# A change to a kernel

A Trainium2 kernel in raw Bass. Each change is traced through the code before it is run; then its result is given, and at the end why.

## The inputs

From the reference program:

~~~python
kernel_name = 'mk_early_fusion_d1_tok_img768_r4_623f56'
~~~

The reference program's inputs, by name, type and shape:

~~~text
x: float32 [32, 3, 112, 112]
txt: float32 [32, 32, 192]
L0_tok_pl_w: float32 [192, 3, 16, 16]
L0_tok_pl_b: float32 [192]
L0_tok_pl_dw: float32 [192, 1, 3, 3]
L0_tok_pl_pw: float32 [192, 192, 1, 1]
L0_tok_pl_pwb: float32 [192]
L0_tok_pg_w1: float32 [192, 768, 1, 1]
L0_tok_pg_b1: float32 [192]
L0_tok_pg_dw: float32 [192, 1, 3, 3]
L0_tok_pg_pw: float32 [192, 192, 1, 1]
L0_tok_pg_pwb: float32 [192]
L0_tok_pg_w2: float32 [192, 192, 1, 1]
L0_tok_pg_b2: float32 [192]
L0_tok_alpha: float32 [1, 192, 1, 1]
L0_tok_f1_dw: float32 [192, 1, 3, 3]
L0_tok_f1_pw: float32 [192, 192, 1, 1]
L0_tok_f1_pwb: float32 [192]
L0_tok_f2_dw: float32 [192, 1, 3, 3]
L0_tok_f2_pw: float32 [192, 192, 1, 1]
L0_tok_f2_pwb: float32 [192]
L0_tok_f3_dw: float32 [192, 1, 3, 3]
L0_tok_f3_pw: float32 [192, 192, 1, 1]
L0_tok_f3_pwb: float32 [192]
L0_tok_ln_g: float32 [192]
L0_tok_ln_b: float32 [192]
L0_tok_cls: float32 [1, 1, 192]
L0_attn_w_norm1: float32 [192]
L0_attn_W_in: float32 [384, 192]
L0_attn_W_gate: float32 [384, 192]
L0_attn_W_xproj: float32 [128, 384]
L0_attn_W_dt: float32 [384, 96]
L0_attn_b_dt: float32 [384]
L0_attn_A_log: float32 [384, 16]
L0_attn_D_skip: float32 [384]
L0_attn_W_out: float32 [192, 384]
L0_attn_w_ffn_norm: float32 [192]
L0_attn_W_up: float32 [512, 192]
L0_attn_W_gate_ffn: float32 [512, 192]
L0_attn_W_down: float32 [192, 512]
L0_ffn_ln1_g: float32 [192]
L0_ffn_ln1_b: float32 [192]
L0_ffn_in_proj_w: float32 [576, 192]
L0_ffn_in_proj_b: float32 [576]
L0_ffn_out_proj_w: float32 [192, 192]
L0_ffn_out_proj_b: float32 [192]
L0_ffn_ln2_g: float32 [192]
L0_ffn_ln2_b: float32 [192]
L0_ffn_router_w: float32 [8, 192]
L0_ffn_router_b: float32 [8]
L0_ffn_w1: float32 [8, 192, 768]
L0_ffn_b1: float32 [8, 768]
L0_ffn_w2: float32 [8, 768, 192]
L0_ffn_b2: float32 [8, 192]
~~~

## The kernel

This version passes the check below. Parts that the changes do not touch are left out, as marked.

~~~python
import itertools
from contextlib import ExitStack
import numpy as np
import concourse.bass as bass
from concourse import mybir
F32 = mybir.dt.float32
BF16 = mybir.dt.bfloat16
I32 = mybir.dt.int32
ALU = mybir.AluOpType
ACT = mybir.ActivationFunctionType
AX = mybir.AxisListType
B = 32
# ... lines 13 to 17 left out
S = 1 + PATCHES + TXT
# ... lines 19 to 23 left out
    def __init__(self, eng, sem, base=0):
        self.eng, self.sem, self.base, self.n = eng, sem, base, 0
# ... lines 26 to 78 left out
def tokenizer(nc, ctx, at, ps, H, vec, ident, eye, xcol, w_pl, w_pg, had, pw_mix, w96, vecs, pwb_row, lng_row, lnb_row, cls_row, txt):
    if True:
# ... lines 81 to 83 left out
        def sem(name):
            sems.append(ctx.enter_context(nc.semaphore(name)))
            return sems[-1]
# ... lines 87 to 144 left out
        def dw(eng, own, src, dst, tiles, c, col, done, given=None, read=None, tap=tap, parts=TAP_PARTS):
# ... lines 146 to 165 left out
            eng.sem_inc(done, 1)
        def tiles_before(w, k):
            return sum(0 <= w_ - k_ - 1 < CH for w_ in range(w + 1) for k_ in range(2) if (w_, k_) < (w, k))
# ... lines 169 to 298 left out
        def scalar(act, tail):
# ... lines 300 to 303 left out
            for k, row in enumerate((pwb_row, lng_row, lnb_row)):
                act.dma_start(rows[:, k, :], row.rearrange("(a c) -> a c", a=1).broadcast_to([TWO, D])).then_inc(s_rows, 16)
# ... lines 306 to 407 left out
        def vector(v, tail):
# ... lines 409 to 416 left out
            def take_rows(c):
                for n in range(c * FILLS, (c + 1) * FILLS):
                    v.wait_ge(s_f[2], n + 1)
                    v.tensor_tensor(T0[:, 2 * n:2 * n + 2, :], f3_bank[n % 2].rearrange("p (j c) -> p j c", j=2),
                                    rows[:, 0:1, :].broadcast_to([TWO, 2, D]), ALU.add).then_inc(s_t0, 1)
# ... lines 422 to 529 left out
N = G * S
ROUNDS = B // G
INNER = 384
NI = INNER // 128
STATE = 16
# ... lines 535 to 541 left out
def at_least(eng, sem, value):
    if not isinstance(value, int) or value > 0:
        eng.wait_ge(sem, value)
# ... lines 545 to 551 left out
def attention_front(nc, ctx, at, ps, H, vec, ident, w_qk, w_v, w_ao, w_r, rows_c, cst):
    def sb(name, shape, dt=F32):
        return nc.alloc_sbuf_tensor_at(name, shape, dt, offset=at[name])
    def sem(name):
        return ctx.enter_context(nc.semaphore(name))
# ... lines 557 to 568 left out
    def loads(sp):
        for dst, src in ((wqk, w_qk), (wv, w_v), (wao, w_ao), (wr, w_r), (cs, cst)):
            sp.dma_start(dst[:], src).then_inc(s_w, 16)
        sp.dma_start(bro[:], rows_c.rearrange("(a n) -> a n", a=1).broadcast_to([S, 2 * D + EXPERTS])).then_inc(s_w, 16)
# ... lines 573 to 604 left out
    def project(pe, name, m_, done):
        for k in range(2):
            mm = pe.matmul(ps[:, BANKS[name], 0:N], wqk[:, k, m_, :], x2T[:, k, :], start=k == 0, stop=k == 1)
        mm.then_inc(done, 1)
# ... lines 609 to 621 left out
            act.activation(x2T[:, k, :], ps[0:HD, place(f"RT{k}"), 0:N], ACT.Identity, bias=vec[0:HD, V_LN1_B + k:V_LN1_B + k + 1],
                           scale=vec[0:HD, V_LN1_G + k:V_LN1_G + k + 1]).then_inc(s_x2T, 1)
    def keep_queries(act, j, par, place):
        for m_ in range(3):
            act.wait_ge(s_q, j * 3 + (m_ + 1))
            act.activation(qT[:, par, m_, :], ps[:, place(f"Q{m_}"), 0:N], ACT.Identity, bias=qb[:, m_:m_ + 1],
                           scale=0.25).then_inc(s_qT, 1)
    def keep_keys(act, j, par, m_, place):
        act.wait_ge(s_k, j * 3 + (m_ + 1))
        for h in range(4):
            c = slice(32 * h, 32 * h + 32)
            a = act.activation(kB[c, par, m_, :, h, :], ps[c, place(f"K{m_}"), 0:N].rearrange("p (g s) -> p g s", g=G),
                               ACT.Identity, bias=vec[c, V_KB + m_:V_KB + m_ + 1])
        a.then_inc(s_kT, 1)
    bv = bro[:, 0:D].rearrange("p (a h d) -> p a h d", a=1, h=HEADS)
    def keep_values(v, j, par, place):
        for h in range(2):
            v.wait_ge(s_v, j * 2 + (h + 1))
            for c in range(2):
                n = v.tensor_tensor(V[:, par, 2 * h + c, :, 0:DH],
                                    ps[0:S, place(f"V{h}"), c * D:(c + 1) * D].rearrange("p (h d) -> p h d", h=HEADS),
                                    bv[:, 0], ALU.add)
            n.then_inc(s_V, 1)
    fr.mv, fr.r1, fr.r12, fr.nh, fr.wqk, fr.wv, fr.wao, fr.wr, fr.bro, fr.cs = mv, r1, r12, nh[:, 0, :], wqk, wv, wao, wr, bro, cs
    fr.kB, fr.V, fr.XS, fr.inc, fr.turned, fr.x2, fr.x2T, fr.qT = kB, V, XS, inc, turned, x2, x2T, qT
    fr.s_w, fr.s_cst, fr.s_x2, fr.s_tr, fr.s_x2T, fr.s_q, fr.s_k, fr.s_qT, fr.s_kT, fr.s_v, fr.s_V, fr.s_r1 = (
        s_w, s_cst, s_x2, s_tr, s_x2T, s_q, s_k, s_qT, s_kT, s_v, s_V, s_r1)
    fr.loads, fr.fills, fr.stats, fr.roots, fr.rows_in, fr.turn, fr.project, fr.values = loads, fills, stats, roots, rows_in, turn, project, values
    fr.scale_bias, fr.keep_rows, fr.keep_queries, fr.keep_keys, fr.keep_values, fr.place = (
        scale_bias, keep_rows, keep_queries, keep_keys, keep_values, lambda name: BANKS[name])
    return fr
def mamba(nc, ctx, block, at, ps, tok, fr, H, vec, ident, w_zg, w_x, w_dt, a_log, w_o, w_ug, w_dn, bc_d, xs):
    if True:
        def sb(name, shape, dt=F32):
            return nc.alloc_sbuf_tensor_at(name, shape, dt, offset=at[name])
        def sem(name):
            return ctx.enter_context(nc.semaphore(name))
        mv = sb("b_mv", [S, B, 2]); root = sb("b_root", [S, 2, B]); nb = sb("b_nb", [S, 2, B]); negm = sb("b_negm", [S, B])
        st = sb("b_st", [S, IM, 6]); r1, r12, nb1, nb12 = root[:, 0, :], root[:, 1, :], nb[:, 0, :], nb[:, 1, :]
        wzg = sb("wzg", [128, 3, INNER]); wx = sb("wx", [128, NI, 128]); wdt = sb("wdt", [HD, INNER])
        wo = sb("wo", [128, NI, D]); wug = sb("wug", [128, 3, FFN]); wdn = sb("wdn", [128, NF, D])
        A = sb("A", [128, NI, STATE])
        zero = sb("b_zero", [128, RW])
        s_w = sem("b_w"); s_wA = sem("b_wA"); s_wo = sem("b_wo"); s_wug = sem("b_wug"); s_cst = sem("b_cst"); s_zero = sem("b_zs"); s_zf = sem("b_zf")
        s_own = sem("b_own"); s_left = sem("b_left"); s_var = sem("b_var"); s_root = sem("b_roots"); s_nh = sem("b_nhs"); nh = sb("b_nh", [S, 2, IM])
        RING = 4
# ... lines 668 to 673 stand in the diff
        sg = sb("sg", [128, 2, N]); z = sb("z", [128, 2, NI * N]); dtin = sb("dtin", [HD, N])
        BCs = sb("BCs", [2 * STATE, N])
        rl = sb("rl", [128, NI, N]); ax = sb("ax", [128, NI, N]); u = sb("u", [128, NI, N]); lnw = sb("lnw", [128, NI, N])
        dt = sb("dt", [128, 2, NI, N]); dtz = sb("dtz", [128, 2, NI, N])
        BC = sb("BC", [128, STATE // GROUP, 2, GROUP, N]); CL = sb("CL", [128, GROUP, N]); Bx = sb("Bx", [128, RING, NI, N])
        hc = sb("hc", [128, LONG, NI, N]); skip = sb("skip", [128, NI, 128])
        y = sb("y", [128, NI * N]); x1 = sb("x1", [S, G, D]); hf = sb("hf", [S, G, D]); hfT = sb("hfT", [128, 2, N])
        th = sb("th", [128, 2, N]); av = sb("av", [128, NF, N])
        ss = sb("b_ss", [S, G]); ms = sb("b_ms", [S, G]); rr = sb("b_rr", [S, G])
        SIDE, SIDE0, BANK_A, BANK_S, BANK_Y = 2, 6, 0, 2, 4
        HALF = NI * N // 2
        s_A = sem("b_A"); s_A2 = sem("b_A2"); s_r1 = sem("b_r1s")
        s_hn = sem("b_hn"); s_tr = sem("b_tr"); s_hT = sem("b_hT"); s_gt = sem("b_gt"); s_zi = sem("b_zi")
        s_sg = sem("b_sg"); s_z = sem("b_z"); s_xp = sem("b_xp"); s_dtin = sem("b_dtin")
# ... lines 688 to 694 stand in the diff
        hs = ps[:, BANK_S:BANK_S + 2, :].rearrange("p a b -> p (a b)")[:, 0:NI * N]
# ... lines 696 to 701 stand in the diff
                      ("PT0", 0, s_hfT, 2, 1), ("PT1", 0, s_hfT, 2, 2), ("D0", 1, s_xd, 3, 1), ("D1", 1, s_xd, 3, 2),
                      ("D2", 1, s_xd, 3, 3), ("G0", 0, s_av, 4, 1), ("U0", 0, s_av, 4, 1),
                      ("G1", 0, s_av, 4, 2), ("U1", 0, s_av, 4, 2), ("G2", 0, s_av, 4, 3), ("U2", 0, s_av, 4, 3),
                      ("G3", 0, s_av, 4, 4), ("U3", 0, s_av, 4, 4), ("N0", 0, s_H, 2, 3), ("N1", 0, s_H, 2, 4)]
        PLACE = {t[0]: n for n, t in enumerate(SIDE_TILES)}
        def bank(name):
            return SIDE0 + PLACE[name] % SIDE
        WIDE = {f"{w_}{m}": BANK_Y + (2 * m + k) % 4 for m in range(FFN // 128) for k, w_ in enumerate("GU")}
        WIDE.update(N0=BANK_Y, N1=BANK_Y + 1)
        def is_last(p):
            return isinstance(p, int) and p == ROUNDS - 1
        def wide(name, p):
            return WIDE[name] if is_last(p) else bank(name)
        def program(engine, scan_first, step, pre, post, ending, side_first=False, done=(), late=lambda: None):
            def turn(i, par, s, last, has_post, has_pre):
                if not side_first:
                    step(i, par, s, last)
                if has_post and not (last and s >= 14):
                    post(i - 1, 1 - par, s, None if last else i + 1)
                if has_pre:
                    pre(i + 1, 1 - par, s, i - 1 if has_post else None)
                if side_first:
                    step(i, par, s, last)
            for s in range(STATE):
                if s not in done:
                    pre(0, 0, s, None)
            scan_first()
            for s in range(STATE):
                turn(0, 0, s, False, False, True)
            late()
            with engine.Fori(0, (ROUNDS - 2) // 2) as t:
                for par in (1, 0):
                    for s in range(STATE):
                        turn(t * 2 + (2 - par), par, s, False, True, True)
            last = ROUNDS - 1
            for s in range(STATE):
                turn(last, 1, s, True, True, False)
            ending(last)
        @block.sync
        def _(sp):
            def tail(point):
                if point == "stages over":
                    for dst, src in ((wzg, w_zg), (wx, w_x), (wdt, w_dt)):
                        sp.dma_start(dst[:], src).then_inc(s_w, 16)
                if point == "last sums":
                    sp.dma_start(A[:], a_log).then_inc(s_wA, 16)
                    for dst, src in ((wo, w_o), (wdn, w_dn)):
                        sp.dma_start(dst[:], src).then_inc(s_wo, 16)
            def fill(j):
                part = BUCKET_ROWS // ROUNDS
                sp.dma_start(xs[j * part:(j + 1) * part, :].rearrange("(n p) c -> p n c", p=128),
                             zero[:].rearrange("p (a c) -> p a c", a=1).broadcast_to([128, part // 128, RW])).then_inc(s_zf, 16)
            tok.sync(sp, tail)
            for j in range(ROUNDS):
                par = j % 2
                sp.wait_ge(s_BCs, j + 1)
                if j >= 2:
                    sp.wait_ge(s_bx, (j - 1) * STATE)
                sp.dma_start(bc_d[par], BCs[:]).then_inc(s_bd, 16)
                sp.wait_ge(s_bd, 16 * (j + 1))
                rows = bc_d[par].rearrange("(a k g s) n -> a g k s n", a=1, k=2, s=GROUP)
                def spread(g, k=slice(0, 2)):
                    dst = BC[:, g, k]
                    if k == slice(1, 2) and g == 3 and par == 1:
                        dst = CL[:].rearrange("p (k s) n -> p k s n", k=1)
                    sp.dma_start(dst, rows[:, g, k].broadcast_to([128, k.stop - k.start, GROUP, N])).then_inc(s_BC[g], 16)
# ... lines 768 to 773 stand in the diff
                spread(3, slice(1, 2))
# ... lines 775 to 780 stand in the diff
                spread(2, slice(0, 1))
                if j >= 1:
                    sp.wait_ge(s_bx, old + 16)
# ... lines 784 to 789 stand in the diff
                    sp.dma_start(wug[:], w_ug).then_inc(s_wug, 16)
                    sp.wait_ge(s_zero, 1)
                    sp.wait_ge(s_left, 4)
                    for s_ in tok.sems:
                        sp.sem_clear(s_)
                    fill(0)
            sp.wait_ge(s_dt, ROUNDS)
            fr.loads(sp)
            for g in range(STATE // GROUP):
                sp.wait_ge(s_BC[g], 16 * PARTS[g] * ROUNDS)
            sp.wait_ge(s_zf, 16 * ROUNDS)
        @block.tensor
        def _(pe):
            def free(name, mine, other):
                n = PLACE[name]
                side = SIDE_TILES[n][1]
                for back in range(1, len(SIDE_TILES) // SIDE + 1):
                    k = n - SIDE * back
                    _, kind, s_free, per, at = SIDE_TILES[k]
                    index = mine if kind == side else other
                    if index is None:
                        continue
                    if k < 0:
                        index = index - 1
                    if not isinstance(index, int) or index >= 0:
                        pe.wait_ge(s_free, index * per + at)
                    return
            def turn(src, names, done, mine, other):
                for k in range(2):
                    free(names[k], mine, other)
                    for q in range(G):
                        mm = pe.transpose(ps[:, bank(names[k]), q * S:(q + 1) * S], src[:, q, k * 64:k * 64 + 128], ident[0:S, 0:S])
                    mm.then_inc(done, 1)
            def pair(banks, w, x, m, done):
                c_ = slice(m * 128, (m + 1) * 128)
                for k in range(2):
                    pe.matmul(ps[:, banks[k], 0:N], w[:, k, c_], x[:, 0, :], start=True, stop=False)
                for k in range(2):
                    half = slice(64 * k, 64 * k + 64)
                    pe.matmul(ps[:, banks[k], 0:N], w[half, 2, c_], x[half, 1, :], start=False, stop=True).then_inc(done[k], 1)
            def step_size(name, m, j, other):
                free(name, j, other)
                pe.matmul(ps[:, bank(name), 0:N], wdt[:, m * 128:(m + 1) * 128], dtin[:], start=True, stop=True).then_inc(s_dtp, 1)
            def pre(j, par, s, other):
                if s == 2:
                    pe.wait_ge(s_hn, j + 1)
# ... lines 836 to 843 left out
                if s == 6:
                    pe.wait_ge(s_z, j * 3 + 3)
                    free("X", j, other)
                    for k in range(NI):
                        mm = pe.matmul(ps[:, bank("X"), 0:N], wx[:, k, :], z[:, par, k * N:(k + 1) * N],
                                       start=k == 0, stop=k == NI - 1)
# ... lines 850 to 856 left out
            def post(p, par, s, other):
                if s == 1:
                    pe.wait_ge(s_y, p + 1)
                    for h in range(2):
                        free(f"O{h}", p, other)
                        for q in range(2):
                            c = (2 * h + q) * S
                            for k in range(NI):
                                mm = pe.matmul(ps[0:S, bank(f"O{h}"), q * D:(q + 1) * D], y[:, k * N + c:k * N + c + S], wo[:, k, :],
                                               start=k == 0, stop=k == NI - 1)
                        mm.then_inc(s_o, 1)
                if s == 7:
                    pe.wait_ge(s_hf, p + 1)
                    if other is not None:
                        pe.wait_ge(s_dtin, other + 1)
                    turn(hf, ("PT0", "PT1"), s_tr2, p, other)
                if s in (10, 11, 12, 13):
                    m = s - 10
                    if m == 0:
                        pe.wait_ge(s_hfT, p * 2 + 2)
                    if not is_last(p):
                        free(f"U{m}", p, other)
                    elif m >= 2:
                        pe.wait_ge(s_av, p * 4 + (m - 1))
                    pair((wide(f"G{m}", p), wide(f"U{m}", p)), wug, hfT, m, (s_g, s_up))
                if s == 14:
                    pe.wait_ge(s_av, p * 4 + 4)
                    for h in range(2):
                        if not is_last(p):
                            free(f"N{h}", p, other)
                        for q in range(2):
                            c = (2 * h + q) * S
                            for k in range(NF):
                                mm = pe.matmul(ps[0:S, wide(f"N{h}", p), q * D:(q + 1) * D], av[:, k, c:c + S], wdn[:, k, :],
                                               start=k == 0, stop=k == NF - 1)
                        mm.then_inc(s_dn, 1)
            def first():
                pe.wait_ge(tok.s_t0, CH * IM // 4)
                pe.sem_inc(s_left, 1)
                pe.wait_ge(s_cst, 2)
            def add_y(i, par, s):
                if s == SKIP:
                    if isinstance(i, int) and i == 0:
                        pe.wait_ge(s_skip, 1)
                    for h, m, a, b in PIECES:
                        pe.matmul(ps[:, BANK_Y + h, a - h * HALF:b - h * HALF], skip[:, m, :], z[:, par, a:b], start=False, stop=False)
                pe.wait_ge(s_hc, i * STATE + (s + 1))
# ... lines 904 to 909 stand in the diff
            def step(i, par, s, last):
                add_y(i, par, s)
            def late():
                pe.wait_ge(s_wo, 32)
                pe.wait_ge(s_wug, 16)
            EARLY = (2, 3, 4)
            def tail(point):
                for s in {"first gates": (2, 3), "second gates": (4,)}[point]:
                    pre(0, 0, s, None)
            def ending(last):
                post(last - 1, 0, 14, None)
                post(last - 1, 0, 15, None)
                post(last, 1, 1, None)
                fr.turn(pe)
                post(last, 1, 7, None)
                post(last, 1, 10, None)
                post(last, 1, 11, None)
                pe.wait_ge(fr.s_w, 16 * 6)
                pe.wait_ge(fr.s_x2T, 2)
                fr.project(pe, "Q0", 0, fr.s_q)
                fr.project(pe, "Q1", 1, fr.s_q)
                fr.project(pe, "Q2", 2, fr.s_q)
                fr.project(pe, "K0", 3, fr.s_k)
                post(last, 1, 12, None)
                post(last, 1, 13, None)
                pe.wait_ge(fr.s_qT, 2)
                fr.project(pe, "K1", 4, fr.s_k)
                fr.project(pe, "K2", 5, fr.s_k)
                post(last, 1, 14, None)
                post(last, 1, 15, None)
                pe.wait_ge(fr.s_qT, 3)
                pe.wait_ge(fr.s_kT, 1)
                fr.values(pe)
            tok.tensor(pe, tail)
            program(pe, first, step, pre, post, ending, side_first=True, done=EARLY, late=late)
        @block.scalar
        def _(act):
            def keep_turned(dst, names, v_, done, kept, j):
                high = slice(64, 128)
                act.wait_ge(done, j * 2 + 1)
                act.activation(dst[:, 0, :], ps[:, bank(names[0]), 0:N], ACT.Identity, bias=0.0, scale=vec[:, v_:v_ + 1]).then_inc(kept, 1)
                act.wait_ge(done, j * 2 + 2)
                for rows in (high, slice(0, 64)):
                    a = act.activation(dst[rows, 1, :], ps[high, bank(names[1]), 0:N], ACT.Identity, bias=0.0, scale=vec[high, v_ + 1:v_ + 2])
                a.then_inc(kept, 1)
            def rows_of(j, q):
# ... lines 956 to 961 left out
            def logarithm(j):
                act.wait_ge(s_u, j + 1)
                act.activation(f2(lnw[:]), f2(u[:]), ACT.Ln, bias=1.0).then_inc(s_c1, 1)
            def pre(j, par, s, other):
# ... lines 966 to 980 left out
                if s == 6:
                    act.wait_ge(s_xp, j + 1)
                    at_least(act, s_bd, j * 16)
# ... lines 984 to 988 left out
                if s == 9:
                    softplus_in(j, 2)
                    act.wait_ge(s_xd, j * 3 + 3)
                    act.activation(f2(u[:]), f2(ax[:]), ACT.Exp, scale=-1.0).then_inc(s_u, 1)
# ... lines 993 to 1022 left out
            def decays(i, par, t):
                for h, parts in ((0, ((0, 0, G, 0), (1, 0, G // 2, N))), (1, ((1, G // 2, G, 0), (2, 0, G, N // 2)))):
                    at_least(act, s_scan, 2 * (i * STATE + t) + (h - 1))
                    if t % STATE == 0 and h == 0:
                        act.wait_ge(s_dt, i + t // STATE + 1)
                    for m, g0, g1, c in parts:
                        w = (g1 - g0) * S
                        a = act.activation(ps[:, BANK_A + h, c:c + w].rearrange("p (g t) -> p g t", t=S)[:, :, 1:S],
                                           dt[:, (par + t // STATE) % 2, m, g0 * S:g1 * S].rearrange("p (g t) -> p g t", t=S)[:, :, 1:S],
                                           ACT.Exp, scale=A[:, m, t % STATE:t % STATE + 1])
                    a.then_inc(s_ab, 1)
            def first():
                act.sem_inc(s_left, 1)
                act.wait_ge(s_A2, 1)
                act.activation(f2(A[:]), f2(A[:]), ACT.Exp).then_inc(s_A, 1)
                act.wait_ge(s_A, 1)
                act.activation(f2(A[:]), f2(A[:]), ACT.Copy, scale=-1.0).then_inc(s_A, 1)
# ... lines 1040 to 1043 left out
            def drain(p):
                act.wait_ge(s_ys, p * STATE + STATE)
                act.activation(y[:].rearrange("p (a n) -> p a n", a=2), ps[:, BANK_Y:BANK_Y + 2, 0:HALF], ACT.Copy).then_inc(s_y, 1)
            def step(i, par, s, last):
# ... lines 1048 to 1051 left out
                if s == 3 and isinstance(i, int) and i == 0:
                    act.wait_ge(s_bx, 1)
                    for m in range(NI):
                        a = act.activation(skip[:, m, :], ident[:], ACT.Copy, scale=vec[:, V_DSKIP + m:V_DSKIP + m + 1])
                    a.then_inc(s_skip, 1)
# ... lines 1057 to 1079 left out
            program(act, first, step, pre, post, ending, side_first=True, done=(1, 2, 3, 4), late=late)
        @block.vector
        def _(v):
# ... lines 1083 to 1085 left out
            def chunk_stats(c):
# ... lines 1087 to 1096 left out
                own.did(v.tensor_scalar(negm[:, a], mv[:, a, 0], -1.0, None, ALU.mult))
                own.need(own.n)
                v.sem_inc(s_var, 1)
            def pre(j, par, s, other):
                if s in (3, 4, 5):
                    m = s - 3
                    v.wait_ge(s_sg, j * 3 + (m + 1))
                    v.wait_ge(s_zi, j * 3 + (m + 1))
                    v.scalar_tensor_tensor(z[:, par, m * N:(m + 1) * N], sg[:, m % 2, :], 1.0, ps[:, bank(f"RI{m}"), 0:N],
                                           ALU.add, ALU.mult).then_inc(s_z, 1)
                if s == 10 and isinstance(j, int) and j == 0:
                    v.wait_ge(s_u, 1)
                    v.tensor_scalar(f2(ax[:]), f2(u[:]), 1.0, -1.0, ALU.add, ALU.add).then_inc(s_w1, 1)
                    v.wait_ge(s_w1, 1)
                    v.tensor_tensor(f2(ax[:]), f2(u[:]), f2(ax[:]), ALU.subtract).then_inc(s_sp, 1)
                    v.wait_ge(s_sp, 1)
                    v.tensor_tensor(f2(ax[:]), f2(ax[:]), f2(rl[:]), ALU.add).then_inc(s_sp, 1)
                    v.wait_ge(s_sp, 2)
                    v.wait_ge(s_c1, 1)
                    v.wait_ge(tok.s_sum, 8 * 2 * CH)
                    v.tensor_tensor(f2(dt[:, par]), f2(ax[:]), f2(lnw[:]), ALU.add).then_inc(s_dt, 1)
                    v.wait_ge(s_dt, 1)
                    v.tensor_tensor(f2(dtz[:, par]), f2(dt[:, par]), z[:, par, :], ALU.mult).then_inc(s_dtz, 1)
            def post(p, par, s, other):
                if s == 1:
                    v.wait_ge(s_xl, (p + 1) * G)
                    for h in range(2):
                        v.wait_ge(s_o, p * 2 + (h + 1))
                        v.tensor_tensor(x1[:, 2 * h:2 * h + 2, :], xl[:, par, 2 * h:2 * h + 2, :],
                                        ps[0:S, bank(f"O{h}"), 0:2 * D].rearrange("p (j c) -> p j c", j=2), ALU.add).then_inc(s_x1, 1)
                if s in (10, 11, 12, 13):
                    m = s - 10
                    v.wait_ge(s_th, p * 4 + (m + 1))
                    v.scalar_tensor_tensor(th[:, m % 2, :], th[:, m % 2, :], 1.0, ps[:, wide(f"G{m}", p), 0:N], ALU.add, ALU.mult).then_inc(s_tv, 1)
                    v.wait_ge(s_tv, p * 4 + (m + 1))
                    v.wait_ge(s_up, p * 4 + (m + 1))
                    v.scalar_tensor_tensor(av[:, m, :], th[:, m % 2, :], 0.5, ps[:, wide(f"U{m}", p), 0:N], ALU.mult, ALU.mult).then_inc(s_av, 1)
                if s in (14, 15):
                    h = s - 14
                    if h == 0:
                        v.wait_ge(s_add, p + 1)
                    v.wait_ge(s_dn, p * 2 + (h + 1))
                    v.tensor_tensor(H[:, bass.ds(p * G + 2 * h, 2), :], x1[:, 2 * h:2 * h + 2, :],
                                    ps[0:S, wide(f"N{h}", p), 0:2 * D].rearrange("p (j c) -> p j c", j=2), ALU.add).then_inc(s_H, 1)
            def scan(i, t):
                for h in range(2):
# ... lines 1143 to 1151 stand in the diff
                scan(0, 0)
# ... lines 1153 to 1162 stand in the diff
                if point == "last but one taps":
                    v.wait_ge(tok.s_cls, 32)
                    chunk_stats(0)
                    v.wait_ge(s_w, 48)
                    v.tensor_scalar(wzg[:, 1, :], wzg[:, 1, :], 0.5, None, ALU.mult)
                    v.tensor_scalar(wzg[64:128, 2, :], wzg[64:128, 2, :], 0.5, None, ALU.mult).then_inc(s_cst, 1)
                if point == "last wave":
                    v.wait_ge(tok.s_lr, CH - 1)
                    pre(0, 0, 3, None)
                if point == "last taps":
                    pre(0, 0, 4, None)
                if point == "last rows":
                    v.wait_ge(tok.s_t0, CH * IM // 4)
                    v.wait_ge(tok.s_lr, CH)
                    v.memset(ps[:, BANK_A:BANK_A + 2, :], 0.0).then_inc(s_cst, 1)
                    pre(0, 0, 5, None)
            tok.vector(v, tail)
            v.sem_inc(s_H, 2)
            v.wait_ge(s_wA, 16)
            v.tensor_scalar(f2(A[:]), f2(A[:]), 80.0, None, ALU.min).then_inc(s_A2, 1)
            for c in range(1, CH):
                chunk_stats(c)
            def ending(last):
                post(last - 1, 0, 14, None)
                post(last - 1, 0, 15, None)
                fr.stats(v, own, 0)
                post(last, 1, 1, None)
                v.wait_ge(fr.s_r1, 1)
                fr.rows_in(v, 0)
                v.wait_ge(s_H, 2 * ROUNDS)
                fr.stats(v, own, 1)
                post(last, 1, 10, None)
                post(last, 1, 11, None)
                v.wait_ge(fr.s_tr, 2)
                fr.rows_in(v, 1)
                post(last, 1, 12, None)
                post(last, 1, 13, None)
                post(last, 1, 14, None)
                post(last, 1, 15, None)
                v.wait_ge(s_H, 2 * ROUNDS + 2)
                fr.stats(v, own, 2)
                v.wait_ge(fr.s_w, 16 * 6)
                v.wait_ge(fr.s_cst, 4)
                fr.keep_values(v, 0, 0, fr.place)
            program(v, first, step, pre, post, ending, done=(3, 4, 5, 6))
        @block.gpsimd
        def _(g):
            def chunk_roots(c):
                a = slice(c * IM, (c + 1) * IM)
                g.wait_ge(s_var, c + 1)
                g.tensor_tensor(root[:, :, a], root[:, :, a], nh[:], ALU.pow).then_inc(s_root, 1)
                g.wait_ge(s_root, c + 1)
                g.tensor_tensor(nb[:, :, a], root[:, :, a], negm[:, a].rearrange("p (a b) -> p a b", a=1).broadcast_to([S, 2, IM]),
                                ALU.mult).then_inc(s_r1, 1)
            def pre(j, par, s, other):
                if s in (10, 11) and isinstance(j, int) and j == 0:
                    return
                if s == 10:
                    g.tensor_scalar(f2(ax[:]), f2(u[:]), 1.0, -1.0, ALU.add, ALU.add).then_inc(s_w1, 1)
                    g.wait_ge(s_w1, j + 1)
                    g.tensor_tensor(f2(ax[:]), f2(u[:]), f2(ax[:]), ALU.subtract).then_inc(s_sp, 1)
                    g.wait_ge(s_sp, j * 2 + 1)
                    g.tensor_tensor(f2(ax[:]), f2(ax[:]), f2(rl[:]), ALU.add).then_inc(s_sp, 1)
                if s == 11:
                    g.wait_ge(s_c1, j + 1)
                    g.wait_ge(s_sp, j * 2 + 2)
                    g.tensor_tensor(f2(dt[:, par]), f2(ax[:]), f2(lnw[:]), ALU.add).then_inc(s_dt, 1)
                    g.wait_ge(s_dt, j + 1)
                    g.tensor_tensor(f2(dtz[:, par]), f2(dt[:, par]), z[:, par, :], ALU.mult).then_inc(s_dtz, 1)
            def post(p, par, s, other):
                if s == 4:
                    g.wait_ge(s_ms, p + 1)
                    g.tensor_tensor(rr[:], ms[:], nh[:, 0, 0:G], ALU.pow).then_inc(s_rr, 1)
                if s == 6:
                    g.wait_ge(s_hf, p + 1)
                    for k in range(2):
                        n = g.tensor_tensor(x1[:, 2 * k:2 * k + 2, :], x1[:, 2 * k:2 * k + 2, :],
                                            H[:, bass.ds(p * G + 2 * k, 2), :], ALU.add)
                    n.then_inc(s_add, 1)
            def inputs(i, par, t):
                if t % GROUP == 0:
                    g.wait_ge(s_BC[t % STATE // GROUP], (i + t // STATE + 1) * 16 * PARTS[t % STATE // GROUP])
                at_least(g, s_scan, 2 * (i * STATE + (t - RING + 1)))
                if t % STATE == 0:
                    g.wait_ge(s_dtz, i + t // STATE + 1)
                p = (par + t // STATE) % 2
                g.tensor_tensor(Bx[:, t % RING], dtz[:, p],
                                BC[:, t % STATE // GROUP, 0, t % GROUP, :].rearrange("p (a n) -> p a n", a=1).broadcast_to([128, NI, N]),
                                ALU.mult).then_inc(s_bx, 1)
            def first():
                g.wait_ge(tok.s_tapped, CH)
                g.wait_ge(tok.s_dwf[2], CH)
                g.sem_inc(s_left, 1)
# ... lines 1256 to 1261 stand in the diff
                    inputs(i, par, s + AHEAD)
            def tail(point):
                chunk_roots(0)
            g.memset(nh[:], -0.5).then_inc(s_nh, 1)
            g.wait_ge(s_nh, 1)
            tok.gpsimd(g, tail)
            for c in range(1, CH):
                chunk_roots(c)
            g.memset(zero[:], 0.0).then_inc(s_zero, 1)
            def ending(last):
                g.wait_ge(s_ys, (ROUNDS - 1) * STATE + SKIP + 1)
                g.wait_ge(s_bx, ROUNDS * STATE)
                fr.fills(g, lambda: g.wait_ge(s_hc, ROUNDS * STATE))
                fr.roots(g, 0)
                post(last, 1, 4, None)
                post(last, 1, 6, None)
                fr.roots(g, 1)
                fr.roots(g, 2)
            program(g, first, step, pre, post, ending)
        left = Stage()
        left.s_H, left.s_add = s_H, s_add
        return left
K_NORM, K_PICK, K_RANK, K_GATES, K_PLACE = 8, 7, 13, 6, 4
FIRST = 12
HANDED = 7
FULL_ROUNDS = 4
assert (FULL_ROUNDS * G * S * 2 - EXPERTS * 127) // 128 >= FIRST
def attention(nc, ctx, block, at, ps, fr, left, H, out, xs, W1, W2, te, to, ident, vec, w1d, w2d, b1d, b2d):
    if True:
        def sb(name, shape, dt=F32):
            return nc.alloc_sbuf_tensor_at(name, shape, dt, offset=at[name])
        def sem(name):
            return ctx.enter_context(nc.semaphore(name))
        mv, r1, r12, nh, wqk, wv, wao, wr, bro, cs = fr.mv, fr.r1, fr.r12, fr.nh, fr.wqk, fr.wv, fr.wao, fr.wr, fr.bro, fr.cs
        kB, V, XS, inc, turned, x2, x2T, qT = fr.kB, fr.V, fr.XS, fr.inc, fr.turned, fr.x2, fr.x2T, fr.qT
        s_w, s_cst, s_x2, s_tr, s_x2T, s_q, s_k, s_qT, s_kT, s_v, s_V, s_r1 = (
            fr.s_w, fr.s_cst, fr.s_x2, fr.s_tr, fr.s_x2T, fr.s_q, fr.s_k, fr.s_qT, fr.s_kT, fr.s_v, fr.s_V, fr.s_r1)
        Mx = sb("Mx", [S, EXPERTS, G + 1])
        tri, ones, iota_e, first_row, keep, token, iota_t = (
            cs[:, a_:b_] for a_, b_ in itertools.pairwise(itertools.accumulate(
                (0, S, S, EXPERTS, EXPERTS, EXPERTS * (G + 1), B, TILES + 1))))
        x = sb("c_x", [S, 2, D]); XN = sb("XN", [S, 2, G, D]); xnT = turned[:, 0:2 * N].rearrange("p (k n) -> p k n", k=2)
        st = sb("c_st", [S, G, 6]); mg = sb("c_mg", [S, G, 2]); ms = sb("c_ms", [S, G]); rr = sb("c_rr", [S, G])
        W = [S, G, EXPERTS]
        L = sb("c_L", W); eq = sb("c_eq", W); tt = sb("c_t", W); l2 = sb("c_l2", W); sel = [sb(f"c_sel{k}", W) for k in range(2)]
        m = [sb(f"c_m{k}", [S, G]) for k in range(2)]; it = sb("c_it", [S, G]); d_ = sb("c_d", [S, G]); e2 = sb("c_e2", [S, G])
# ... lines 1308 to 1357 left out
        def _(sp):
# ... lines 1359 to 1369 left out
            sp.dma_start(ex.b2[:], b2d.rearrange("(a e) d -> a e d", a=1).broadcast_to([128, EXPERTS, D])).then_inc(s_b2, 16)
# ... lines 1371 to 1383 left out
            for done in s_late:
                sp.wait_ge(done, 16 * 2 * G)
# ... lines 1386 to 1389 left out
        def _(pe):
# ... lines 1391 to 1393 left out
            pe.sem_inc(s_px, 1)
# ... lines 1395 to 1402 left out
            def turn(src, names, done, i):
                for k in range(2):
# ... lines 1405 to 1408 left out
                    mm.then_inc(done, 1)
            def project(name, m_, done, j):
# ... lines 1411 to 1413 left out
                mm.then_inc(done, 1)
# ... lines 1415 to 1455 left out
            def step(i, par, q):
                g = i * G + q
                if behind(i, q, 0):
# ... lines 1459 to 1461 left out
                    at_least(pe, s_E, g)
# ... lines 1463 to 1470 left out
                if behind(i, q, 2):
# ... lines 1472 to 1477 left out
                    at_least(pe, s_x3, i * G + (q - 3))
# ... lines 1479 to 1597 left out
        def _(v):
# ... lines 1599 to 1604 left out
            def step(i, par, q):
                if behind(i, q, 0):
# ... lines 1607 to 1610 left out
                    at_least(v, s_pt, i * G + (q - 1))
                    for a in range(2):
                        n = v.tensor_tensor(E[:, q % 2, 6 * a:6 * a + 6, :], sc[:, a],
                                            mx[:, q % 2, 6 * a:6 * a + 6].rearrange("p (h a) -> p h a", a=1).broadcast_to([S, 6, S]),
                                            ALU.subtract)
                    n.then_inc(s_E, 1)
                if behind(i, q, 2):
# ... lines 1618 to 1622 left out
                    v.tensor_tensor(ao[:, c % 2], o[:, :, 0:DH], rc[:, c % 2].rearrange("p (h a) -> p h a", a=1).broadcast_to([S, HEADS, DH]),
# ... lines 1624 to 1636 left out
                if behind(i, q, 3):
# ... lines 1638 to 1640 left out
                    if c == 0:
                        at_least(v, s_add, r - 1)
# ... lines 1643 to 1665 left out
            def norm(p, par, q):
                if q == 3:
                    own = Own(v, s_own, p * K_NORM)
                    v.wait_ge(s_x3, p * G + G)
                    v.sem_inc(s_step, 1)
# ... lines 1671 to 1673 left out
                    v.sem_inc(s_step, 1)
# ... lines 1675 to 1679 left out
            ie = iota_e.rearrange("p (a e) -> p a e", a=1).broadcast_to(W)
            def col(a):
                return a.rearrange("p (b a) -> p b a", a=1).broadcast_to(W)
# ... lines 1683 to 1693 left out
            def pick(p):
# ... lines 1695 to 1698 left out
                v.tensor_tensor(L[:], ps[0:S, bank("LG"), 0:G * EXPERTS].rearrange("p (b e) -> p b e", b=G),
                                bro[:, 2 * D:].rearrange("p (a e) -> p a e", a=1).broadcast_to(W), ALU.add).then_inc(s_L, 1)
# ... lines 1701 to 1710 left out
            def rank(p):
# ... lines 1712 to 1723 left out
                v.sem_inc(s_M, 1)
# ... lines 1725 to 1737 left out
            def offsets(p):
# ... lines 1739 to 1741 left out
                v.tensor_tensor(sl[:], ps[0:S, bank("PX"), 0:G * EXPERTS].rearrange("p (e q) -> p q e", q=G),
                                first_row.rearrange("p (a e) -> p a e", a=1).broadcast_to(W), ALU.add).then_inc(s_sl, 1)
# ... lines 1744 to 1761 left out
            def which_experts(first, number, le):
                TW = [1, number, EXPERTS]
                do(v.tensor_tensor(le[:], ct[:].rearrange("p (a e) -> p a e", a=1).broadcast_to(TW),
                                   iota_t[0:1, 0:number].rearrange("p (t a) -> p t a", a=1).broadcast_to(TW), ALU.is_le))
                do(v.tensor_reduce(tf[:, 0:number], le[:], AX.X, ALU.add))
                own.did(v.tensor_scalar(te[:, first:first + number], tf[:, 0:number], float(EXPERTS - 1), None, ALU.min))
                do(v.tensor_tensor(le[:], le[:], hop[:].rearrange("p (a e) -> p a e", a=1).broadcast_to(TW), ALU.mult))
            def which_rows(first, number, le, starts):
# ... lines 1770 to 1774 left out
                v.sem_inc(s_tab, 1)
# ... lines 1776 to 1829 left out
        def _(g):
# ... lines 1831 to 1888 left out
            t.done()
def experts(nc, ctx, at, ps, out, W1, W2, te, to, ident, vec, xs, s_s, s_tab, s_b2):
    if True:
        def sb(name, shape, dt=F32):
            return nc.alloc_sbuf_tensor_at(name, shape, dt, offset=at[name])
        def sem(name):
            return ctx.enter_context(nc.semaphore(name))
# ... lines 1896 to 1901 left out
        s_ht = sem("e_ht"); s_hT = sem("e_hT"); s_y = sem("e_y"); s_yb = sem("e_yb"); s_yt = sem("e_yt"); s_add = sem("e_add")
# ... lines 1903 to 1936 left out
        def tensor(pe):
# ... lines 1938 to 1941 left out
            def turn(j, p):
                pe.wait_ge(s_xg[p], per_slot(j, p))
                if not isinstance(j, int) or j >= 3:
                    at_least(pe, s_xT, j)
# ... lines 1946 to 1948 left out
            def up(j, p4, e):
# ... lines 1950 to 1952 left out
                at_least(pe, s_ge, j)
# ... lines 1954 to 1961 left out
            def flip(j, p):
                pe.wait_ge(s_ge, j + 1)
                at_least(pe, s_hT, j)
# ... lines 1965 to 1967 left out
            def down(j, p, e, between):
                pe.wait_ge(s_hT, j + 1)
                at_least(pe, s_yb, j)
# ... lines 1971 to 1975 left out
                mm.then_inc(s_y, 1)
# ... lines 1977 to 2033 left out
        def vector(v):
# ... lines 2035 to 2053 left out
            def step(j, p4):
# ... lines 2055 to 2067 left out
                if is_tile(j - 1):
                    n = (p4 + 3) % 4
                    v.wait_ge(s_y, j)
# ... lines 2071 to 2082 left out
        def gpsimd(g):
# ... lines 2084 to 2091 left out
            def done():
# ... lines 2093 to 2096 left out
            t.add, t.done, t.high_rows = add, done, high_rows
# ... lines 2098 to 2135 left out
def _layout(x):
# ... lines 2137 to 2157 left out
    a["cls_row"] = np.broadcast_to(t["tok_cls"].reshape(1, 192), (32, 192))
# ... lines 2159 to 2172 left out
    a["rows_c"] = np.concatenate([bv, t["ffn_out_proj_b"], t["ffn_router_b"]])
# ... lines 2174 to 2179 left out
    before = np.triu(np.ones((s, s), f32), 1)
    keep = np.ones((8, 5), f32)
    keep[:, 0] = 0
    wide = lambda v: np.broadcast_to(v.reshape(1, -1), (s, v.size))
# ... lines 2184 to 2187 left out
def places(base):
# ... lines 2189 to 2198 left out
    first, top = stack(base, ("rl", NS), ("ax", NS), ("u", NS), ("lnw", NS), ("hn", G * D * F), ("hT", 2 * N * F), ("sg", 2 * N * F),
                       ("dtin", N * F), ("BCs", N * F), ("skip", NI * 128 * F), ("wzg", 4 * INNER * F), ("wx", NI * 128 * F + 544), ("wdt", INNER * F),
                       ("BC", 2 * STATE * N * F))
    first["diag"] = -(-first["dtin"] // 64) * 64
    assert early["xc"] <= first["diag"] and first["diag"] + 9 * HD * F <= first["wzg"] and first["wzg"] <= early["D1"]
    assert top <= late["L2"] and first["BC"] < early["PF0"]
    scan, top = stack(top, ("Bx", 4 * NS), ("CL", 4 * N * F))
    assert top <= late["L2"]
    more, top = stack(late["L2"], ("z", 2 * NS), ("A", NI * STATE * F), ("wo", NI * D * F), ("wdn", NF * D * F))
# ... lines 2208 to 2210 left out
    states, top = stack(top, ("hc", 4 * NS))
# ... lines 2212 to 2223 left out
    assert top <= first["BC"]
# ... lines 2225 to 2230 left out
    top = max(top, first["BC"])
# ... lines 2232 to 2248 left out
def program(nc, io):
    xs = nc.dram_tensor("buckets", (BUCKET_ROWS, RW), F32, kind="Internal").ap()
    bc_d = nc.dram_tensor("bc_rows", (2, 2 * STATE, N), F32, kind="Internal").ap()
    with nc.sbuf_tensor("H", [S, B, D], F32) as H:
        with ExitStack() as ctx, ExitStack() as tok_ctx:
            ps = ctx.enter_context(nc.psum_tensor("ps", [128, 8, BANK], F32))
# ... lines 2255 to 2259 left out
            fr = attention_front(nc, ctx, at, ps, H, vec, ident, io["w_qk"], io["w_v"], io["w_ao"], io["w_r"], io["rows_c"], io["cst"])
# ... lines 2261 to 2280 left out
~~~

## The check

Each version is built for the chip and then run in the instruction-level simulator with its race detector on. The run must end, and the outputs must be finite and agree with the reference within bounds. A version can fail by a data race, a semaphore race, a deadlock, NaN or inf, wrong values, a read of memory that it has not written, or a refusal by the build. The simulator fills memory that was never written with NaN and refuses most reads of bytes that still belong to an earlier tile.

## Change 1, to the kernel above

~~~diff
--- before.py
+++ after.py
@@ -668,6 +668,7 @@
         GROUP = 4
         PARTS = (1, 1, 2, 2)
         SKIP = 9
+        POOLED = (0, 1, 2, 3, 5, 7, 8)
         LONG = 4
         AHEAD = 3
         xl = sb("xl", [S, 2, G, D]); hn = sb("hn", [S, G, D]); hT = sb("hT", [128, 2, N])
@@ -688,7 +689,7 @@
         s_BCs = sem("b_BCs"); s_bd = sem("b_bd"); s_BC = [sem(f"b_BC{g}") for g in range(STATE // GROUP)]
         s_dtp = sem("b_dtp"); s_xd = sem("b_xd"); s_u = sem("b_u")
         s_w1 = sem("b_w1"); s_c1 = sem("b_c1"); s_sp = sem("b_sp"); s_dt = sem("b_dt"); s_dtz = sem("b_dtz")
-        s_ab = sem("b_ab"); s_bx = sem("b_bx"); s_scan = sem("b_scan"); s_hc = sem("b_hc"); s_hm = sem("b_hm"); s_ys = sem("b_ys"); s_skip = sem("b_skip"); s_y = sem("b_y")
+        s_ab = sem("b_ab"); s_bx = sem("b_bx"); s_scan = sem("b_scan"); s_hc = sem("b_hc"); s_hm = sem("b_hm"); s_hp = sem("b_hp"); s_ys = sem("b_ys"); s_skip = sem("b_skip"); s_y = sem("b_y")
         s_o = sem("b_o"); s_x1 = sem("b_x1"); s_sq = sem("b_sqs"); s_ms = sem("b_mss"); s_rr = sem("b_rr2"); s_hf = sem("b_hf"); s_tr2 = sem("b_tr2")
         s_hfT = sem("b_hfT"); s_g = sem("b_g"); s_up = sem("b_up"); s_th = sem("b_th"); s_tv = sem("b_tv"); s_av = sem("b_av"); s_dn = sem("b_dn")
         s_H = sem("b_H"); s_xl = sem("b_xl"); s_add = sem("b_add")
@@ -696,6 +697,10 @@
         PIECES = ((0, 0, 0, N), (0, 1, N, HALF), (1, 1, HALF, 2 * N), (1, 2, 2 * N, 3 * N))
         def f2(t):
             return t.rearrange("p a b -> p (a b)")
+        def pooled(i, s):
+            return i * len(POOLED) + sum(k < s for k in POOLED)
+        def rows_c(par, s):
+            return CL[:, s % GROUP, :] if par == 1 and s // GROUP == 3 else BC[:, s // GROUP, 1, s % GROUP, :]
         SIDE_TILES = [("O0", 0, s_x1, 2, 1), ("O1", 0, s_x1, 2, 2), ("RT0", 1, s_hT, 2, 1), ("RT1", 1, s_hT, 2, 2),
                       ("RG0", 1, s_z, 3, 1), ("RI0", 1, s_z, 3, 1), ("RG1", 1, s_z, 3, 2), ("RI1", 1, s_z, 3, 2),
                       ("RG2", 1, s_z, 3, 3), ("RI2", 1, s_z, 3, 3), ("X", 1, s_dtin, 1, 1),
@@ -768,6 +773,7 @@
                 old = (j - 1) * STATE
                 if j >= 1:
                     sp.wait_ge(s_hc, old + 4)
+                    sp.wait_ge(s_hp, pooled(j - 1, 4))
                 spread(0)
                 if j >= 2:
                     sp.wait_ge(s_hc, old)
@@ -775,6 +781,7 @@
                 if j >= 1:
                     fill(j)
                     sp.wait_ge(s_hc, old + 8)
+                    sp.wait_ge(s_hp, pooled(j - 1, 8))
                 spread(1)
                 if j >= 1:
                     sp.wait_ge(s_bx, old + 12)
@@ -784,6 +791,7 @@
                 spread(3, slice(0, 1))
                 if j >= 1:
                     sp.wait_ge(s_hc, old + 12)
+                    sp.wait_ge(s_hp, pooled(j - 1, 12))
                 spread(2, slice(1, 2))
                 if j == 0:
                     sp.wait_ge(tok.s_out[CH - 1], 32)
@@ -904,6 +912,8 @@
                 if s == 0:
                     at_least(pe, s_y, i)
                 for h in range(2):
+                    if h == 1 and s in POOLED:
+                        pe.wait_ge(s_hp, pooled(i, s) + 1)
                     mm = pe.matmul(ps[:, BANK_Y + h, 0:HALF], ident[:], f2(hc[:, s % LONG])[:, h * HALF:(h + 1) * HALF],
                                    start=s == 0, stop=s == STATE - 1)
                 mm.then_inc(s_ys, 1)
@@ -1143,9 +1153,12 @@
                     v.wait_ge(s_ab, 2 * (i * STATE + t) + (h + 1))
                     if h == 0:
                         v.wait_ge(s_bx, i * STATE + (t + 1))
-                    at_least(v, s_hc if h else s_hm, i * STATE + t)
+                    at_least(v, s_hc if h or (t - 1) % STATE in POOLED else s_hm, i * STATE + t)
+                    direct = h == 1 and t % STATE in POOLED
+                    if direct:
+                        at_least(v, s_ys, i * STATE + (t - LONG + 1))
                     c = slice(h * HALF, (h + 1) * HALF)
-                    v.tensor_tensor_scan(hs[:, c], ps[:, BANK_A + h, 0:HALF], f2(Bx[:, t % RING])[:, c],
+                    v.tensor_tensor_scan((f2(hc[:, t % LONG]) if direct else hs)[:, c], ps[:, BANK_A + h, 0:HALF], f2(Bx[:, t % RING])[:, c],
                                          0.0, ALU.mult, ALU.add).then_inc(s_scan, 1)
             def first():
                 v.sem_inc(s_left, 1)
@@ -1153,10 +1166,14 @@
             def step(i, par, s, last):
                 v.wait_ge(s_scan, 2 * (i * STATE + s) + 2)
                 at_least(v, s_ys, i * STATE + (s - LONG + 1))
-                C = CL[:, s % GROUP, :] if par == 1 and s // GROUP == 3 else BC[:, s // GROUP, 1, s % GROUP, :]
-                for a, b, done in ((0, 2, s_hm), (2, 3, s_hc)):
-                    v.tensor_tensor(hc[:, s % LONG, a:b], hs.rearrange("p (a n) -> p a n", a=NI)[:, a:b],
-                                    C.rearrange("p (a n) -> p a n", a=1).broadcast_to([128, b - a, N]), ALU.mult).then_inc(done, 1)
+                C, out = rows_c(par, s), f2(hc[:, s % LONG])
+                if s in POOLED:
+                    v.tensor_tensor(out[:, 0:N], hs[:, 0:N], C, ALU.mult).then_inc(s_hm, 1)
+                    v.tensor_tensor(out[:, N:HALF], hs[:, N:HALF], C[:, 0:HALF - N], ALU.mult).then_inc(s_hc, 1)
+                else:
+                    for a, b, done in ((0, 2, s_hm), (2, 3, s_hc)):
+                        v.tensor_tensor(hc[:, s % LONG, a:b], hs.rearrange("p (a n) -> p a n", a=NI)[:, a:b],
+                                        C.rearrange("p (a n) -> p a n", a=1).broadcast_to([128, b - a, N]), ALU.mult).then_inc(done, 1)
                 if not last or s + 1 < STATE:
                     scan(i, s + 1)
             def tail(point):
@@ -1256,6 +1273,11 @@
                 for t in range(AHEAD):
                     inputs(0, 0, t)
             def step(i, par, s, last):
+                if s - 1 in POOLED:
+                    C, out = rows_c(par, s - 1), f2(hc[:, (s - 1) % LONG])
+                    g.wait_ge(s_scan, 2 * (i * STATE + s))
+                    g.tensor_tensor(out[:, HALF:2 * N], out[:, HALF:2 * N], C[:, HALF - N:N], ALU.mult)
+                    g.tensor_tensor(out[:, 2 * N:3 * N], out[:, 2 * N:3 * N], C, ALU.mult).then_inc(s_hp, 1)
                 if s == 10 and not last:
                     g.wait_ge(s_u, i + 2)
                 if not last or s + AHEAD < STATE:
~~~

### Trace

1. The diff in order.
 - `POOLED = (0, 1, 2, 3, 5, 7, 8)` names seven of the sixteen states. `s_hp` is a new semaphore.
 - `pooled(i, s)` counts pooled states before (i, s). `rows_c(par, s)` returns the [128, N] row of C.
 - Sync: before `spread(0)`, `spread(1)` and `spread(2, slice(1, 2))`, a wait on `s_hp` joins the one on `s_hc`.
 - Tensor `add_y`: before the h=1 matmul of a pooled state, a wait on `s_hp`.
 - Vector `scan`: for a pooled t, the h=1 scan writes `hc[:, t % LONG]` columns HALF:3N instead of `hs`, after a wait on `s_ys`. The h=0 scan waits on `s_hc` when state t-1 is pooled.
 - Vector `step`: for a pooled s, the products cover only columns 0:N (`s_hm`) and N:HALF (`s_hc`).
 - Gpsimd `step`: for a pooled s-1, two in-place products on `hc` cover HALF:2N and 2N:3N. The second increments `s_hp`.

2. Shapes and columns. NI = 3, so HALF = 3N//2. With G = 4 and N = 4S, HALF = 6S and HALF-N = 2S. Vector writes `out[:, 0:N]` with C and `out[:, N:HALF]` with `C[:, 0:2S]`. Gpsimd writes HALF:2N, width 2S, with `C[:, HALF - N:N]`, also 2S, and then 2N:3N with C. All 3N columns get their product once, with the right column of C. The scan halves still split at a multiple of S, where the decay column holds zero.

3. Operand legality. `hs` is a view of `ps`, banks 2 and 3. Does gpsimd touch it? Its operands are `out` from `hc` and C from `BC` or `CL`, all allocated by `sb`, so SBUF. The direct scan reads one PSUM operand (bank BANK_A+1) and one SBUF operand (`Bx`) and writes SBUF. The products read one PSUM and one SBUF operand, as before.

4. Counts of `s_hp`. Gpsimd runs `step` for every s in 0..15 in every round, the last included, since the new block stands outside the `not last` tests. Increments come at s = 1, 2, 3, 4, 6, 8, 9: seven a round. The tensor wait for state 0 is 7i+1, for state 3 is 7i+4, for state 5 is 7i+5, and for state 8 is 7i+7. Each equals the count after the right product. One engine alone increments it.

5. Does the last gpsimd product stand for the first? The first has no increment. The Trainium skill's GPSIMD page says core k handles the same 16 partitions of each instruction and finishes its share of N before starting N+1, and completion needs all eight cores. Both products keep to their own partitions, so completion of the second means both are done. C was brought by DMA and the scanned values by vector; neither comes from a preceding Pool write on another core.

6. Gpsimd reads. `g.wait_ge(s_scan, 2 * (i * STATE + s))` for state s-1 means both its scans: for s=1, i=0 the value is 2. C for state s-1 needs its DMA: `inputs` for t up to s+2 has already run, and at t % 4 == 0 it waited `s_BC` for the full `PARTS` count. For state 8, group 2, the wait came at t=8, in step 5, with PARTS 2, so both DMAs are covered.

7. Overwriting C. At j=1 `spread(0)` waits `s_hc` 4 and `s_hp` pooled(0,4)=4; states 0..3 are the gpsimd readers. `spread(1)` waits 6, covering states 5 and 7. The k=1 part of group 2 waits 7, covering state 8. The remaining suspicion is group 3 and `CL`, whose spread has no new wait. No state above 8 is pooled, so gpsimd never reads them. The k=0 parts of groups 2 and 3 are read only by `inputs`, covered by the `s_bx` waits.

8. Overwriting `hs`. After pooled state t-1, both vector products read `hs` in 0:HALF, and the second increments `s_hc`. The h=0 scan waits `s_hc` i*16+t, so both reads are over. After a non-pooled state, the `s_hm` product reads 0:2N, which contains 0:HALF. The h=1 non-direct scan at t=4 writes the upper `hs` before anything reads it, so no unwritten PSUM is read. At t=16, `(t - 1) % STATE` = 15 picks `s_hm`, and `t % STATE` = 0 is pooled: both correct.

9. The slot of `hc`. The direct scan of t writes slot t % 4 one step earlier than before. Its wait is `s_ys` i*16+t-3: state t-4 has been summed. At t=5: `s_ys` 2, state 1 summed. At t=16: i*16+13, state 12 summed. Tensor's `s_ys` increment sits on the h=1 matmul, which itself waited `s_hp` when pooled, so the old gpsimd write is ordered before the new vector write. At i=0, t<4 the wait is absent and the slot is fresh.

10. Does the first direct write hit tokenizer bytes? `first` is `sem_inc(s_left)` then `scan(0, 0)`. Formerly the first write to `hc` followed `s_scan` 2, itself following `s_ab` 2 and `s_bx` 1. The h=1 scan now follows exactly these `s_ab` and `s_bx` waits, so it has the same cross-engine predecessors as the old first write.

11. Tensor reads. The h=0 matmul follows `s_hc` i*16+s+1, after both lower products in vector order. The h=1 matmul spans HALF:3N; for a pooled state it is all gpsimd's and `s_hp` covers it. For a non-pooled state `s_hc` covers it.

12. Deadlock? Gpsimd step s now waits `s_scan` 2(16i+s); `inputs` for t=s+3 already had `2 * (i * STATE + (t - RING + 1))`, the same number. The scan of s-1 needs `s_bx` 16i+s, produced at step s-4. Vector at step s, scanning s+1, needs state s-3 summed, hence gpsimd step s-2, which needs the scan of s-3, long issued. Tensor at a pooled state s needs gpsimd into turn s+1. Gpsimd post 4 needs `s_ms` and lies before the product of state 5. Post 6 needs `s_hf` and lies before that of state 7, where tensor's own post 7 waits `s_hf` already. The scalar lines that make `s_ms` and `s_hf` are left out; in the printed lines no cycle appears. Gpsimd pre 10 and 11 come after the last pooled product of the round. Sync waits on round j-1 at gpsimd steps 4, 8 and 9, while `inputs(i, par, 16)` first needs the next group 0 at step 13. No cycle.

13. The end. `fr.fills` follows `s_ys` (ROUNDS-1)*16+10, which implies all `s_hp`. Scalar's drain waits for all `s_ys`; vector's step 15 waits `s_ys` through state 11, past state 8. Later reuse is ordered after the gpsimd accesses.

14. One more semaphore: the total cannot be formed from printed lines. `rows_c` does not shadow a parameter of `mamba`.

15. Weighing: no fault found. The riskiest access is the early direct write into `hc` beside gpsimd's in-place product; it is closed by `at_least(v, s_ys, i * STATE + (t - LONG + 1))` together with tensor's wait on `s_hp`. The forecast is a pass, with residual risk in the left-out scalar order and the semaphore total.

Verdict before the run: it passes the check (chance of passing: 88 in 100).

### Result

The version passed the check. It also gave the right result on a Trainium2 chip.

## Why change 1 passed

A near version failed with a data race:

~~~text
RaceCondition: Single-core race (core 0)
READ(hc_128) without proper synchronization with prior op WRITE(hc_128) which is DVE instruction #609, but this READ is only synchronized with DVE instructions through #608.
Prior Instruction I-4220 : DVE TensorTensor wait:S[b_scan]>=2 out=[dt.float32@hc_128_set:[[3936, 128], [1, 328]]] in=[dt.float32@ps_set+1024:[[4096, 128], [1, 328]], dt.float32@BC_125_set+1312:[[10496, 128], [1, 328]]] op=AluOpType.mult 
[cut]
~~~

From that version to this one:

~~~diff
--- before.py
+++ after.py
@@ -1154,5 +1154,5 @@
                     if h == 0:
                         v.wait_ge(s_bx, i * STATE + (t + 1))
-                    at_least(v, s_hc if h else s_hm, i * STATE + t)
+                    at_least(v, s_hc if h or (t - 1) % STATE in POOLED else s_hm, i * STATE + t)
                     direct = h == 1 and t % STATE in POOLED
                     if direct:
@@ -1169,7 +1169,6 @@
                 C, out = rows_c(par, s), f2(hc[:, s % LONG])
                 if s in POOLED:
-                    v.tensor_tensor(out[:, 0:N], hs[:, 0:N], C, ALU.mult)
-                    v.tensor_tensor(out[:, N:HALF], hs[:, N:HALF], C[:, 0:HALF - N], ALU.mult).then_inc(s_hm, 1)
-                    v.sem_inc(s_hc, 1)
+                    v.tensor_tensor(out[:, 0:N], hs[:, 0:N], C, ALU.mult).then_inc(s_hm, 1)
+                    v.tensor_tensor(out[:, N:HALF], hs[:, N:HALF], C[:, 0:HALF - N], ALU.mult).then_inc(s_hc, 1)
                 else:
                     for a, b, done in ((0, 2, s_hm), (2, 3, s_hc)):
~~~

The place that could most easily break is the signal that vector's two lower products are finished. Tensor's h=0 matmul reads `hc` columns 0:HALF after waiting only on `s_hc`. Here each product carries its own increment: `C, ALU.mult).then_inc(s_hm, 1)` and `C[:, 0:HALF - N], ALU.mult).then_inc(s_hc, 1)`. The second product's completion, after the first on vector's FIFO queue, raises `s_hc`.

The near version gave the first product no increment, put `s_hm` on the second, and raised `s_hc` by a bare `v.sem_inc(s_hc, 1)`. The skill's PSUM page states the rule: a sequencer-only increment can fire while earlier engine work is in flight.

The message fits. #609 is a product 328 wide, which is N, at the start of `hc`, with C at `BC`+1312 = 4·328, the k=1 row of state 0: the first product of state 0. The reader is synchronized only through #608. The reader is cut; likely it is tensor's identity matmul.

With `s_hm` no longer on the last product, the next h=0 scan must wait on `s_hc`; `(t - 1) % STATE in POOLED` does that. Gpsimd's upper half is closed by `pe.wait_ge(s_hp, pooled(i, s) + 1)`.

The trace in hindsight. The forecast was right. Steps 8 and 11 decide it: step 8 notes that the second product increments `s_hc`, and step 11 rests the h=0 matmul on it. Neither says why it matters that the increment sits on the product, and step 15 ranked the direct write into `hc` as riskiest instead. Recounted: seven `s_hp` increments a round, waits 7i+1, 7i+4, 7i+5, 7i+7, sync waits 4, 6, 7, and `s_ys` 2 at t=5 and 13 at t=16 of round 0. Step 12 rested on left-out scalar lines and step 14 on an unprinted semaphore total; the passing build and run settle both.

To carry over. When a change splits or reassigns products between engines, check that no semaphore a reader waits on is raised by a bare `sem_inc` after the last producing instruction, with neither a wait on that instruction nor an explicit drain between. When an increment moves, recheck which semaphore the next overwrite waits for.
